# A change to a kernel

A Trainium2 kernel in raw Bass. Each change is traced through the code before it is run; then its result is given, and at the end why.

## The inputs

From the reference program:

~~~python
kernel_name = 'mk_conv_seq_d4_conv_nhwc384_r4_cfc780'
~~~

The reference program's inputs, by name, type and shape:

~~~text
x: float32 [16, 56, 56, 96]
L0_conv_mask_matrix: float32 [1024, 1, 49, 49]
L0_conv_norm1_scale: float32 [96]
L0_conv_norm1_bias: float32 [96]
L0_conv_qkv_w: float32 [96, 288]
L0_conv_qkv_b: float32 [288]
L0_conv_rel_bias_table: float32 [169, 12]
L0_conv_proj_w: float32 [96, 96]
L0_conv_proj_b: float32 [96]
L0_conv_norm2_scale: float32 [96]
L0_conv_norm2_bias: float32 [96]
L0_conv_mlp_w1: float32 [96, 384]
L0_conv_mlp_b1: float32 [384]
L0_conv_mlp_w2: float32 [384, 96]
L0_conv_mlp_b2: float32 [96]
L1_conv_norm1_w: float32 [96]
L1_conv_norm1_b: float32 [96]
L1_conv_qkv_w: float32 [96, 288]
L1_conv_qkv_b: float32 [288]
L1_conv_rel_bias_table: float32 [169, 12]
L1_conv_proj_w: float32 [96, 96]
L1_conv_proj_b: float32 [96]
L1_conv_norm2_w: float32 [96]
L1_conv_norm2_b: float32 [96]
L1_conv_mlp_w1: float32 [96, 384]
L1_conv_mlp_b1: float32 [384]
L1_conv_mlp_w2: float32 [384, 96]
L1_conv_mlp_b2: float32 [96]
L2_conv_norm1_w: float32 [96]
L2_conv_norm1_b: float32 [96]
L2_conv_qkv_w: float32 [288, 96]
L2_conv_qkv_b: float32 [288]
L2_conv_rel_bias_table: float32 [169, 12]
L2_conv_proj_w: float32 [96, 96]
L2_conv_proj_b: float32 [96]
L2_conv_norm2_w: float32 [96]
L2_conv_norm2_b: float32 [96]
L2_conv_fc1_w: float32 [384, 96]
L2_conv_fc1_b: float32 [384]
L2_conv_fc2_w: float32 [96, 384]
L2_conv_fc2_b: float32 [96]
L3_conv_ln1_g: float32 [96]
L3_conv_ln1_b: float32 [96]
L3_conv_qkv_w: float32 [96, 288]
L3_conv_qkv_b: float32 [288]
L3_conv_proj_w: float32 [96, 96]
L3_conv_proj_b: float32 [96]
L3_conv_rpb_table: float32 [169, 4]
L3_conv_ln2_g: float32 [96]
L3_conv_ln2_b: float32 [96]
L3_conv_fc1_w: float32 [96, 384]
L3_conv_fc1_b: float32 [384]
L3_conv_ln3_g: float32 [384]
L3_conv_ln3_b: float32 [384]
L3_conv_fc2_w: float32 [384, 96]
L3_conv_fc2_b: float32 [96]
~~~

## The kernel

This version passes the check below. Parts that the changes do not touch are left out, as marked.

~~~python
import numpy as np
import concourse.bass as bass
from concourse import mybir
from contextlib import ExitStack
F32 = mybir.dt.float32
ALU = mybir.AluOpType
ACT = mybir.ActivationFunctionType
AX = mybir.AxisListType
B, H, W, C = 16, 56, 56, 96
WS, SHIFT = 7, 3
N = WS * WS
NWR = H // WS
PAIRS_IMG = NWR * NWR // 2
ROW2 = 64
TOK = ROW2 + WS * WS
PAIR = 2 * N
IMGS = 4
GROUPS = B // IMGS
NP = IMGS * PAIRS_IMG
QUAD = 4
NQ = NP // QUAD
HID = 4 * C
HC = HID // 128
LAYERS = 4
EPS = 1e-5
HEADS = [12, 12, 12, 4]
KEYROW = 4 * N
TABLE = 2 * WS - 1
HALF = 54
SQUARES = 4 * QUAD * PAIR
SHIFTS = (3 * 12 + 4) * N
FIRST = 3 * PAIRS_IMG
GRP = 32
P = 128
def names(l):
    if l == 0:
        k = ["norm1_scale", "norm1_bias", "qkv_w", "qkv_b", "rel_bias_table", "proj_w", "proj_b",
             "norm2_scale", "norm2_bias", "mlp_w1", "mlp_b1", "mlp_w2", "mlp_b2"]
    elif l == 1:
        k = ["norm1_w", "norm1_b", "qkv_w", "qkv_b", "rel_bias_table", "proj_w", "proj_b",
             "norm2_w", "norm2_b", "mlp_w1", "mlp_b1", "mlp_w2", "mlp_b2"]
    elif l == 2:
        k = ["norm1_w", "norm1_b", "qkv_w", "qkv_b", "rel_bias_table", "proj_w", "proj_b",
             "norm2_w", "norm2_b", "fc1_w", "fc1_b", "fc2_w", "fc2_b"]
    else:
        k = ["ln1_g", "ln1_b", "qkv_w", "qkv_b", "rpb_table", "proj_w", "proj_b",
             "ln2_g", "ln2_b", "fc1_w", "fc1_b", "fc2_w", "fc2_b"]
    roles = ["g1", "b1", "wqkv", "bqkv", "table", "wp", "bp", "g2", "b2", "w1", "c1", "w2", "c2"]
    return {r: f"L{l}_conv_{n}" for r, n in zip(roles, k)}
class Unit:
    def __init__(self, index, count, offset=0, pairs=0, pair_count=None):
        self.base, self.count, self.offset = index, count, offset
        self.pairs, self.pair_count = pairs, pair_count
        self.static = isinstance(index, int)
    def __add__(self, d):
        return Unit(self.base, self.count, self.offset + d, self.pairs, self.pair_count)
    def __sub__(self, d):
        return self + -d
    def pair(self, d):
        return Unit(self.pairs, self.pair_count, self.offset * QUAD + d)
    @property
    def index(self):
        return self.base + self.offset
    @property
    def done(self):
        return self.count + self.offset + 1
# ... lines 67 to 77 left out
    mask = np.where(win[:, None] != win[:, :, None], -100.0, 0.0).astype(np.float32)
# ... lines 79 to 81 left out
        m[ROW2:ROW2 + N, v] = mask[2 * (v // 2) + v % 2]
    c["mask4"] = m.reshape(P, 4 * N)
    return c
def build(nc, d, x_in, out):
    ctx = ExitStack()
    with ctx:
        def sb(name, shape):
            return ctx.enter_context(nc.sbuf_tensor(name, shape, F32))
        def sem(name):
            return ctx.enter_context(nc.semaphore(name))
        x = sb("x", [PAIR, 2 * NP, C])
        mask0 = sb("mask0", [TOK, 2, QUAD, N])
# ... lines 94 to 97 left out
        neghalf = sb("neghalf", [PAIR, QUAD])
# ... lines 99 to 106 left out
        ident = sb("ident", [P, P])
        kmask = sb("kmask", [C, 4])
        average = sb("average", [PAIR, PAIR])
        wqkv = sb("wqkv", [C + 1, LAYERS * 3 * C + 2 * (P - C)])
        wp = sb("wp", [C + 1, LAYERS, C])
        w1 = sb("w1", [C + 1, LAYERS, HID])
        w2 = sb("w2", [P, LAYERS, HC, C])
        c2 = sb("c2", [P, LAYERS, C])
        gb = sb("gb", [C, LAYERS, 4])
        gb3 = sb("gb3", [P, 2, HC])
        w3 = sb("w3", [P, HC, C + 1])
        bias = [sb(f"bias{l}", [P, 1 if l == 0 else 4, HEADS[l] * N]) for l in range(LAYERS)]
        xn = sb("xn", [PAIR, QUAD, C])
        hT = sb("hT", [C + 1, QUAD, 2, N])
        QT = sb("QT", [P, 2, QUAD, PAIR])
        room = sb("room", [P, 2 * QUAD * 2 * KEYROW])
        S = sb("S", [TOK, 2, 12 * N])
        mx = sb("mx", [TOK, 2, 12])
        PT = sb("PT", [PAIR, 4, 6, 2, N])
        Vd = sb("Vd", [PAIR, QUAD, 2, HALF])
        Vbd = sb("Vbd", [PAIR, 2, QUAD, 2, 2, HALF])
        rec = sb("rec", [TOK, QUAD * 12])
        Ot = sb("Ot", [TOK, QUAD, C])
        OT = sb("OT", [C + 1, QUAD, PAIR])
        xn4 = sb("xn4", [PAIR, 2, QUAD, C])
        h4 = sb("h4", [C + 1, 2, QUAD, PAIR])
        G = sb("G", [P, 2, HC, QUAD * PAIR])
# ... lines 134 to 146 left out
        mask4 = G[:, 0, 0, 0:4 * N].rearrange("p (a b) -> p a b", a=4)
        ps = ctx.enter_context(nc.psum_tensor("ps", [P, 8, 512], F32))
        s_const = sem("const_loaded")
        s_braw = sem("bias_raw_loaded")
        s_braw0 = sem("first_bias_raw_loaded")
        s_bsec = sem("bias_raw_copied")
        s_tab = sem("bias_tables_ready")
        s_memset = sem("pads_set")
        s_x = sem("x_loaded")
        s_x0 = sem("first_images_loaded")
        s_const2 = sem("third_layer_loaded")
        s_next = sem("next_group_loaded")
        s_out = sem("x_stored")
        s_fin = sem("group_finished")
# ... lines 161 to 167 left out
        s_mask = [sem("mask_even_loaded"), sem("mask_odd_loaded")]
# ... lines 169 to 196 left out
        PT_BANK = [3, 3, 3, 4]
        O_BANK, Z_BANK, X_BANK = 5, 6, 7
# ... lines 199 to 201 left out
        LAYER_WAITS = LAYERS * NP
        LAYER_QUADS = LAYERS * NQ
        RSTD_PHASES = 2 * LAYERS - 2
        def quad_steps(eng, base, body, full=4, first=0, last=NQ):
            skew, unroll = 2, 2
            pbase = base * QUAD if isinstance(base, int) else eng.snap(base * QUAD)
            for i in range(first - skew, first + full):
                body(Unit(0, base, i, 0, pbase), i, lambda d: first <= i + d < last)
            with eng.Fori(first + full, last - skew - unroll + 1, unroll) as r:
                n = eng.snap(base + r)
                r4 = eng.snap(r * QUAD)
                n4 = eng.snap(pbase + r4)
                nc.disable_value_cache = False
                for j in range(unroll):
                    body(Unit(r, n, j, r4, n4), j, lambda d: True)
                nc.disable_value_cache = True
            for i in range(last - skew, last + skew + 1):
                body(Unit(0, base, i, 0, pbase), i, lambda d: first <= i + d < last)
        def held_steps(eng, base):
            pbase = base * QUAD if isinstance(base, int) else eng.snap(base * QUAD)
            def step(body, i, **more):
                body(Unit(0, base, i, 0, pbase), i, lambda d: 0 <= i + d < NQ, **more)
            return step
        def rolled_steps(eng, base, body, last=NQ - 2):
            first, unroll = 4, 2
            pbase = eng.snap(base * QUAD)
            with eng.Fori(first, last - unroll + 1, unroll) as r:
                n = eng.snap(base + r)
                r4 = eng.snap(r * QUAD)
                n4 = eng.snap(pbase + r4)
                nc.disable_value_cache = False
                for j in range(unroll):
                    body(Unit(r, n, j, r4, n4), j, lambda d: True)
                nc.disable_value_cache = True
        def mlp_into_attention(of_mlp, mlp, of_att, attend):
            of_mlp(mlp, NQ - 2)
            of_att(attend, -2)
            of_mlp(mlp, NQ - 1)
            of_att(attend, -1, slots=(0, 1))
            of_mlp(mlp, NQ)
            of_att(attend, -1, slots=(2, 3))
            of_mlp(mlp, NQ + 1)
        def attention_into_mlp(of_att, attend, of_mlp, mlp):
            of_att(attend, NQ - 2)
            of_att(attend, NQ - 1)
            of_mlp(mlp, -2)
            of_att(attend, NQ, slots=(0, 1, 2))
            of_mlp(mlp, -1)
            of_att(attend, NQ, slots=(3,))
            of_mlp(mlp, 0)
            of_att(attend, NQ + 1)
            of_att(attend, NQ + 2)
            for i in range(1, 4):
                of_mlp(mlp, i)
        def fill(eng, layer):
            base, attend, _, enter, norm, _ = layer(0, 0)
            enter()
            norm()
            for i in (-2, -1):
                held_steps(eng, base)(attend, i)
# ... lines 262 to 283 left out
        def images_of(part):
            return (slice(0, IMGS - 1), slice(IMGS - 1, IMGS), slice(0, IMGS))[part]
        def norm_index(g, k, part):
            return g * 4 + 2 * k + part % 2
        def norm_bank(k, part):
            return X_BANK if k == 1 and part == 0 else O_BANK
        def early(l, i):
            return i.static and i.index < 0
        def turned_at(l, i):
            bank = (4 if i.index == -1 else 0) if early(l, i) else X_BANK
            return ps[0:C, bank, 0:QUAD * PAIR]
        def keys_at(l, i):
            return ps[0:P, 1 if early(l, i) else X_BANK, 0:QUAD * PAIR]
        def queries_at(l, i):
            return ps[0:P, 0 if early(l, i) else Z_BANK, 0:QUAD * PAIR]
        def qkv_at(l, j):
            wide = C if HEADS[l] == 12 else P
            return l * 3 * C + j * wide
        def values_of(t, nh, b):
            width = C // nh + 1
            return t[:, :, b * width:(b + 1) * width]
        def outputs_of(nh):
            width = 2 * (C // nh) + 2
            return ps[0:TOK, O_BANK, 0:QUAD * width * nh // 2].rearrange("p (j b n) -> p j b n", j=QUAD, n=width)
        def stand(eng):
            eng.sem_inc(s_stand, 1)
        def waits(eng):
            def wait(s, p):
                if not (p.static and p.index < 0):
                    eng.wait_ge(s, p.done)
            return wait
        def runs(first, last):
            A = NWR
            for r in range(WS):
                if r + SHIFT < WS:
                    rows = [(slice(first * A, last * A), first * H + r + SHIFT)]
                else:
                    rows = [(slice(m * A, m * A + A - 1), m * H + r + SHIFT) for m in range(first, last)]
                    rows.append((slice(first * A + A - 1, last * A, A), first * H + r + SHIFT - WS))
                for a, row in rows:
                    for w in range(2):
                        for j in range(4):
                            cut = WS if w == 0 else WS - SHIFT
                            q = N * w + WS * r
                            col = WS * (2 * j + w) + SHIFT
                            yield slice(q, q + cut), a, j, row, col
                            if w:
                                yield slice(q + cut, q + WS), a, j, row, (col + cut) % W
        def tokens(eng, g, store, s, first=0, last=IMGS, turn=0, turns=1):
            dram = out if store else x_in
            rows_of = x[:, bass.ds((g % 2) * NP, NP), :].rearrange("p (a j) c -> p a j c", j=4)
            for n, (q, a, j, row, col) in enumerate(runs(first, last)):
                if n % turns != turn:
                    continue
                step = a.step or 1
                count = len(range(a.start, a.stop, step))
                far = bass.AP(dram.tensor, g * (IMGS * H * W * C) + (row * W + col) * C,
                              [[C, q.stop - q.start], [step * WS * W * C, count], [1, C]])
                near = rows_of[q, a, j, :]
                dst, src = (far, near) if store else (near, far)
                eng.dma_start(dst, src).then_inc(s, 16)
        def mask_quad(sp, g, q, slot):
            for w in range(2):
                src = bass.AP(d["L0_conv_mask_matrix"].tensor,
                              (g * NP + q * QUAD) * (2 * N * N) + w * N * N,
                              [[N, N], [2 * N * N, QUAD], [1, N]])
                sp.dma_start(mask0[ROW2 * w:ROW2 * w + N, slot, :, :], src).then_inc(s_mask[slot], 16)
        TOK_DMAS = len(list(runs(0, IMGS)))
        HALF_DMAS = len(list(runs(0, IMGS // 2)))
        n_const, n_const2 = [0], [0]
        def load(eng, dst, src):
            eng.dma_start(dst, src).then_inc(s_const, 16)
            n_const[0] += 16
        def load_weights(eng, l, load):
            k = names(l)
            def row(name):
                return d[k[name]].rearrange("(a n) -> a n", a=1)
            def col(name):
                return d[k[name]].rearrange("(n a) -> n a", a=1)
            dh = C // HEADS[l]
            for rows, src in ((slice(0, C), d[k["wqkv"]]), (slice(C, C + 1), row("bqkv"))):
                for j in range(2):
                    dst, part = wqkv[rows, qkv_at(l, j):qkv_at(l, j + 1)], src[:, C * j:C * (j + 1)]
                    if HEADS[l] == 4:
                        dst = dst.rearrange("c (h n) -> c h n", n=GRP)[:, :, 0:dh]
                        part = part.rearrange("c (h n) -> c h n", n=dh)
                    load(eng, dst, part)
                for a in range(2):
                    at = qkv_at(l, 2) + a * (C // 2)
                    load(eng, wqkv[rows, at:at + C // 2].rearrange("c (t n) -> c t n", n=dh),
                         src[:, 2 * C:3 * C].rearrange("c (t a n) -> c t a n", a=2, n=dh)[:, :, a, :])
            load(eng, wp[0:C, l, :], d[k["wp"]])
            load(eng, wp[C:C + 1, l, :], row("bp"))
            load(eng, w1[0:C, l, :], d[k["w1"]])
            load(eng, w1[C:C + 1, l, :], row("c1"))
            load(eng, w2[:, l, :, :], d[k["w2"]].rearrange("(c p) n -> p c n", p=P))
            load(eng, c2[:, l, :], row("c2").to_broadcast([P, C]))
            for j, n in enumerate(("g1", "b1", "g2", "b2")):
                load(eng, gb[:, l, j:j + 1], col(n))
        def stage(l):
            return room[:, 12 * N * l:12 * N * l + HEADS[l] * N]
        def load_bias(eng, l, loaded):
            nh = HEADS[l]
            for r in range(WS):
                staged = stage(l)[WS * r:WS * (r + 1), :].rearrange("p (h a b) -> p h a b", h=nh, a=WS)
                for rk in range(WS):
                    src = bass.AP(d[names(l)["table"]].tensor, (r + rk) * TABLE,
                                  [[1, WS], [TABLE * TABLE, nh], [1, WS]])
                    eng.dma_start(staged[:, :, rk, :], src).then_inc(loaded, 16)
        @block.sync
        def _(sp):
            nc.disable_value_cache = True
            tokens(sp, 0, False, s_x0, 0, IMGS // 2, turn=0, turns=2)
            tokens(sp, 0, False, s_x, IMGS // 2, IMGS, turn=0, turns=2)
            load(sp, ident[:, :], d["ident"])
            load(sp, kmask[:, :], d["kmask"])
            load(sp, average[:, :], d["average"])
            sp.wait_ge(s_memset, 1)
            for l in (0, 3):
                load_weights(sp, l, load)
            for j, n in enumerate(("L3_conv_ln3_g", "L3_conv_ln3_b")):
                for c in range(HC):
                    load(sp, gb3[:, j, c:c + 1], d[n][P * c:P * (c + 1)].rearrange("(n a) -> n a", a=1))
            load(sp, mask4[:, :, :].rearrange("p a b -> p (a b)"), d["mask4"])
            for q in range(2):
                mask_quad(sp, 0, q, q)
            for g in range(GROUPS):
                for l in range(LAYERS):
# ... lines 412 to 439 left out
                    if l == 1 and g + 1 < GROUPS:
                        if g > 0:
                            sp.wait_ge(s_out, g * (16 * TOK_DMAS))
                        tokens(sp, g + 1, False, s_x)
                    if l == 2:
                        if g + 1 < GROUPS:
                            sp.wait_ge(s_x, (g + 1) * (16 * TOK_DMAS) + 16 * HALF_DMAS)
                        sp.sem_inc(s_next, 1)
            sp.wait_ge(m_res, GROUPS * LAYER_QUADS - NQ // 2)
            stand(sp)
            tokens(sp, GROUPS - 1, True, s_out, 0, IMGS // 2)
            sp.wait_ge(s_fin, GROUPS)
            tokens(sp, GROUPS - 1, True, s_out, IMGS // 2, IMGS, turn=0, turns=2)
            sp.wait_ge(s_out, (GROUPS - 1) * (16 * TOK_DMAS) + 2 * 16 * HALF_DMAS)
            stand(sp)
        @block.gpsimd
        def _(pool):
            for t in (mask0, room, Vbd):
                pool.memset(t[:], 0.0)
            for t in (hT, OT, h4):
                pool.memset(t[:], 1.0)
            for l in range(LAYERS):
                pool.memset(bias[l][:], 0.0)
            pool.memset(wqkv[:, qkv_at(LAYERS - 1, 0):qkv_at(LAYERS - 1, 2)].rearrange("p (h n) -> p h n", n=GRP)[:, :, C // 4:GRP], 0.0)
            pool.memset(eps[:], EPS)
            pool.memset(negone[:], -1.0)
            pool.memset(neghalf[:], -0.5).then_inc(s_memset, 1)
            pool.wait_ge(s_memset, 1)
            for l in range(1, LAYERS):
                load_bias(pool, l, s_braw)
            def pool_load(eng, dst, src):
                eng.dma_start(dst, src).then_inc(s_const2, 16)
                n_const2[0] += 16
            load_weights(pool, 2, pool_load)
            pool.wait_ge(s_braw, 16 * (LAYERS - 1) * WS * WS)
            pool.wait_ge(s_braw0, 16 * WS * WS)
            for l in range(LAYERS):
                pool.dma_start(stage(l)[ROW2:ROW2 + N, :], stage(l)[0:N, :]).then_inc(s_bsec, 16)
            def layer(l, g):
                xb = 0 if isinstance(g, int) else pool.snap((g % 2) * NP, min_val=0, max_val=NP)
                base = 0 if isinstance(g, int) else pool.snap(g * LAYER_QUADS + l * NQ)
                def image_rstd(group, k, part):
                    of = images_of(part)
                    pool.wait_ge(s_nm, norm_index(group, k, part) + 1)
                    pool.tensor_tensor(irstd[:, of], ivar[:, of], neghalf[:, of], ALU.pow).then_inc(s_pow, 1)
                def norm():
                    image_rstd(0, 0, 2)
                    pool.wait_ge(s_pow, 1)
                    pool.sem_inc(s_pow, 1)
                def mean_count(first):
                    count = g * NQ + first.index // QUAD + 1
                    return count if first.static else pool.snap(count)
                def token_rstd(first, phase):
                    count = (g * RSTD_PHASES + phase) * NQ
                    count = count + first.index // QUAD if first.static else pool.snap(count + first.index // QUAD)
                    four = bass.ds(first.index, QUAD)
                    pool.tensor_tensor(rstd[:, four], mv[:, four, 1], eps[:, :], ALU.add).then_inc(s_ve, 1)
                    pool.wait_ge(s_ve, count + 1)
                    stand(pool)
                    pool.tensor_tensor(rstd[:, four], rstd[:, four], neghalf[:, :], ALU.pow).then_inc(s_rstd, 1)
                    if l == LAYERS - 1:
                        minus = mean_count(first)
                        pool.tensor_tensor(nmr[:, four], mv[:, four, 0], negone[:, :], ALU.mult).then_inc(l_neg, 1)
                        pool.wait_ge(s_rstd, count + 1)
                        pool.wait_ge(l_neg, minus)
                        stand(pool)
# ... lines 506 to 508 left out
                def masked(quad, j, s):
                    if s == 0:
                        loaded = (g * NQ + quad.index - j % 2 + 2) * 16
                        pool.wait_ge(s_mask[j % 2], loaded if quad.static else pool.snap(loaded))
                    masks_of = mask0[:, j % 2, s, :].unsqueeze(1).to_broadcast([TOK, 12, N])
                    pool.tensor_tensor(masked_bias[:, s % 2, :, :],
                                       bias[0][0:TOK, 0, :].rearrange("p (h k) -> p h k", k=N), masks_of,
                                       ALU.add).then_inc(a_mb, 1)
# ... lines 517 to 555 left out
                def enter():
                    if l == 0:
                        pool.sem_inc(a_xc, NQ)
                mwait = waits(pool)
                def mlp(i, j0, on):
# ... lines 561 to 565 left out
                    if on(1):
# ... lines 567 to 569 left out
                        b = c2[0:PAIR, l, :].unsqueeze(1).to_broadcast([PAIR, QUAD, C])
                        pool.tensor_tensor(v, v, b, ALU.add).then_inc(m_c2, 1)
                    if l < LAYERS - 1 and on(-2):
                        mwait(m_mv, i - 2)
                        token_rstd(Unit((i - 2).index * QUAD, None), 2 * l)
                    if l == LAYERS - 1 and on(0):
                        pool.wait_ge(l_sq, g * NQ + i.index + 1)
                        mwait(m_w2, i - 2)
                        pool.tensor_tensor(Gs[:, s, :], G2[:, 0, :], G2[:, 1, :], ALU.add).then_inc(l_half, 1)
                        pool.wait_ge(l_half, g * NQ + i.index + 1)
                        pool.tensor_tensor(Gs[:, s, :], Gs[:, s, :], G2[:, 2, :], ALU.add).then_inc(l_sum, 1)
                    if l == LAYERS - 1 and on(-1):
                        o = (s + 1) % 2
# ... lines 583 to 593 left out
        def _(act):
            tokens(act, 0, False, s_x0, 0, IMGS // 2, turn=1, turns=2)
            tokens(act, 0, False, s_x, IMGS // 2, IMGS, turn=1, turns=2)
            act.wait_ge(s_memset, 1)
            load_bias(act, 0, s_braw0)
            load_weights(act, 1, load)
            act.wait_ge(s_const, n_const[0])
            act.wait_ge(s_const2, n_const2[0])
            def layer(l, g):
                xb = 0 if isinstance(g, int) else act.snap((g % 2) * NP, min_val=0, max_val=NP)
                base = 0 if isinstance(g, int) else act.snap(g * LAYER_QUADS + l * NQ)
# ... lines 605 to 607 left out
                def attend(i, j, on, slots=range(QUAD)):
                    o = (j + 1) % 2
                    def key_slot(a):
                        return act.activation(
                            Kbd[:, o, :, :, a, :].rearrange("p j w n -> p (j w) n"),
                            keys_at(l, i)[0:C, :].rearrange("p (g n) -> p g n", n=N), ACT.Copy, scale=kmask[:, a:a + 1])
                    for s in slots:
                        if l == 0 and s == 0 and on(2):
# ... lines 616 to 622 left out
                            act.activation(xn[:, :, :], x[:, bass.ds(xb + ahead.index * QUAD, QUAD), :],
                                           ACT.Identity, bias=nmr[:, at], scale=vpe[:, at]).then_inc(a_xn, 1)
                        e = (s + 1) % 2
                        prior = i.pair(s - 1)
# ... lines 627 to 666 left out
                def mlp(i, j0, on):
                    s = j0 % 2
                    if on(1):
# ... lines 670 to 672 left out
                        act.activation(h4[0:C, t, :, :].rearrange("p a b -> p (a b)"),
                                       ps[0:C, t, 0:QUAD * PAIR], ACT.Identity,
                                       bias=gb[:, l, 3:4], scale=gb[:, l, 2:3]).then_inc(m_h, 1)
                    if l == LAYERS - 1 and i.static and i.index == -2:
                        act.wait_ge(l_nmr, lbase + NQ // 2)
# ... lines 678 to 690 left out
                    if on(0):
                        mwait(m_w1, i)
                        mwait(m_w2, i - 2)
                        func = ACT.Gelu_apprx_tanh if l == 0 else ACT.Gelu
                        act.activation(G[:, s, :, :], ps[:, 2:2 + HC, 0:QUAD * PAIR], func).then_inc(m_g, 1)
                        if l == LAYERS - 1:
                            mwait(m_g, i)
# ... lines 698 to 702 left out
            with act.Fori(0, GROUPS) as g:
                all_layers(act, layer, g)
            act.wait_ge(s_fin, GROUPS)
            tokens(act, GROUPS - 1, True, s_out, IMGS // 2, IMGS, turn=1, turns=2)
        @block.tensor
        def _(pe):
            pe.wait_ge(s_const, n_const[0])
            pe.wait_ge(s_const2, n_const2[0])
            pe.wait_ge(s_memset, 1)
            pe.wait_ge(s_w3, 1)
            for c in range(HC):
                pe.matmul(ps[:, 0, 0:C], share3, w3[:, c, 0:C], start=(c == 0), stop=(c == HC - 1))
# ... lines 715 to 719 left out
            def layer(l, g):
# ... lines 721 to 725 left out
                def busy(bank, times, wide=512):
                    for _ in range(times):
                        pe.matmul(ps[:, bank, 512 - wide:512], ident[:, :], w2[:, :, :, :].rearrange("p l c n -> p (l c n)")[:, 0:wide], start=True, stop=True)
                def average_of(group, k, part, n):
                    of = images_of(part)
                    pe.wait_ge(s_avg, norm_index(group, k, part) * 4 + 2 * n + 1)
                    pe.matmul(ps[0:PAIR, norm_bank(k, part), of], average[:, :], isum[:, of],
                              start=True, stop=True).then_inc(s_avg, 1)
                def norm():
                    for n in range(2):
                        busy(2, 4)
                        average_of(0, 0, 2, n)
                def attend(i, j, on, slots=range(QUAD)):
                    t, o = j % 2, (j + 1) % 2
                    def project(dst, which):
                        at = slice(qkv_at(l, which), qkv_at(l, which + 1))
                        return pe.matmul(dst[0:at.stop - at.start, :], wqkv[:, at],
                                         hT[:, :, :, :].rearrange("p j w n -> p (j w n)"), start=True, stop=True)
# ... lines 744 to 861 left out
                def first(p, t, bank):
                    mwait(m_xn, p)
                    for j in range(QUAD):
                        last = pe.transpose(ps[0:C, bank, PAIR * j:PAIR * (j + 1)], xn4[:, t, j, :], ident[0:PAIR, 0:PAIR])
                    last.then_inc(m_t, 1)
# ... lines 867 to 894 left out
        def _(dve):
            def stats(u, half, at, n, t, bn):
                stand(dve)
                for j in range(n):
                    last = dve.bn_stats(bst[:, t, j, :], x[:, half + (at + j), :])
                last.then_inc(bn, 1)
            def aggregate(u, n, t, bn, ag):
                dve.wait_ge(bn, u.done)
                stand(dve)
                for j in range(n):
                    last = dve.bn_aggr(agg[:, t, j, :], bst[:, t, j, :])
                last.then_inc(ag, 1)
            def keep(u, at, n, t, ag, kept):
                dve.wait_ge(ag, u.done)
                dve.tensor_copy(mv[:, bass.ds(at, n), :], agg[:, t, 0:n, :]).then_inc(kept, 1)
            def all_stats(u, half, at, n, t, bn, ag, kept):
                stats(u, half, at, n, t, bn)
                aggregate(u, n, t, bn, ag)
                keep(u, at, n, t, ag, kept)
            def load_stats(i, j, on):
                if on(0):
                    stats(i, 0, i.index * QUAD, QUAD, j % 2, x_bn)
                if on(-1):
                    aggregate(i - 1, QUAD, (j + 1) % 2, x_bn, x_agg)
                    keep(i - 1, (i - 1).index * QUAD, QUAD, (j + 1) % 2, x_agg, x_mv)
            dve.wait_ge(s_x0, 16 * HALF_DMAS)
            quad_steps(dve, 0, load_stats, 2, 0, NQ // 2)
            dve.wait_ge(s_x, 16 * HALF_DMAS)
            quad_steps(dve, 0, load_stats, 2, NQ // 2, NQ)
            dve.wait_ge(s_memset, 1)
            dve.wait_ge(s_const, n_const[0])
            dve.wait_ge(s_const2, n_const2[0])
            dve.memset(share3, 1.0 / HID)
            dve.memset(w3[:, :, C], 1.0 / HID)
            for c in range(HC):
# ... lines 930 to 934 left out
            dve.tensor_tensor(w3[:, :, 0:C], w3[:, :, 0:C], ps[:, 0, 0:C].unsqueeze(1).to_broadcast([P, HC, C]),
                              ALU.subtract)
            dve.tensor_tensor(c2[:, LAYERS - 1, :], c2[:, LAYERS - 1, :], ps[:, 1, 0:C], ALU.add).then_inc(s_w3, 1)
            dve.wait_ge(s_braw, 16 * (LAYERS - 1) * WS * WS)
            dve.wait_ge(s_braw0, 16 * WS * WS)
            dve.wait_ge(s_bsec, 16 * LAYERS)
            for l in range(LAYERS):
                nh = HEADS[l]
                for v in range(1 if l == 0 else 4):
                    for w in range(2):
                        r = slice(ROW2 * w, ROW2 * w + N)
                        dst = bias[l][r, v, :].rearrange("p (h k) -> p h k", k=N)
                        src = stage(l)[r, :].rearrange("p (h k) -> p h k", k=N)[:, :, ::-1]
                        if l == 0:
                            last = dve.tensor_copy(dst, src)
                        else:
                            last = dve.tensor_tensor(dst, src, mask4[r, v, :].unsqueeze(1).to_broadcast([N, nh, N]),
                                                     ALU.add)
                last.then_inc(s_tab, 1)
            dve.wait_ge(s_tab, LAYERS)
            def layer(l, g):
                known_group = isinstance(g, int)
                xb = 0 if known_group else dve.snap((g % 2) * NP, min_val=0, max_val=NP)
# ... lines 958 to 965 left out
                def image_views(part):
                    of = images_of(part)
                    means = mv[:, :, 0].rearrange("p (i a) -> p i a", i=IMGS)[:, of, :]
                    dev = vpe[:, :].rearrange("p (i a) -> p i a", i=IMGS)[:, of, :]
                    pairs = slice(of.start * PAIRS_IMG, of.stop * PAIRS_IMG)
                    imb = imean[:, of].unsqueeze(2).to_broadcast([PAIR, of.stop - of.start, PAIRS_IMG])
                    return of, means, dev, pairs, imb
                def image_sums(group, k, part):
                    of, means, _, _, _ = image_views(part)
                    done = FIRST // QUAD if part == 0 else NQ
                    if k:
                        dve.wait_ge(a_mv, base + done)
                    else:
                        dve.wait_ge(x_mv, group * NQ + done)
                    stand(dve)
                    dve.reduce_sum(isum[:, of], means, axis=AX.X).then_inc(s_avg, 1)
                def image_squares(group, k, part):
                    of, means, dev, pairs, imb = image_views(part)
                    at, ch = norm_index(group, k, part) * 4, norm_index(group, k, part) * 6
                    dve.wait_ge(s_avg, at + 2)
                    stand(dve)
                    dve.tensor_copy(imean[:, of], ps[0:PAIR, norm_bank(k, part), of]).then_inc(s_chain, 1)
# ... lines 988 to 999 left out
                def image_var(group, k, part):
                    of, means, _, _, imb = image_views(part)
                    dve.wait_ge(s_avg, norm_index(group, k, part) * 4 + 4)
                    stand(dve)
                    dve.tensor_scalar(ivar[:, of], ps[0:PAIR, norm_bank(k, part), of], EPS, None,
                                      ALU.add).then_inc(s_nm, 1)
                    dve.tensor_copy(means, imb).then_inc(s_chain, 1)
                def image_scale(group, k, part):
                    of, _, dev, pairs, _ = image_views(part)
                    dve.wait_ge(s_pow, norm_index(group, k, part) + 1)
                    stand(dve)
                    dve.tensor_copy(dev, irstd[:, of].unsqueeze(2).to_broadcast(
                        [PAIR, of.stop - of.start, PAIRS_IMG])).then_inc(s_chain, 1)
                    dve.wait_ge(s_chain, norm_index(group, k, part) * 6 + 6)
                    stand(dve)
                    if k == 0:
                        dve.scalar_tensor_tensor(nmr[:, pairs], mv[:, pairs, 0], -1.0, vpe[:, pairs], ALU.mult,
                                                 ALU.mult).then_inc(s_nmr, 1)
                    stand(dve)
                def norm():
                    image_sums(0, 0, 2)
                    image_squares(0, 0, 2)
                    image_var(0, 0, 2)
                    image_scale(0, 0, 2)
                    dve.wait_ge(s_nmr, 1)
                    for s, n in ((s_avg, 4), (s_chain, 6), (s_nm, 1), (s_nmr, 1)):
                        dve.sem_inc(s, n)
                scale = vpe if l == 0 else rstd
                def normed(dst, p):
                    return dve.tensor_scalar(dst, x[:, xb + p, :], mv[:, p, 0:1], scale[:, bass.ds(p, 1)],
                                             ALU.subtract, ALU.mult)
                Ops = outputs_of(nh)
                def enter():
                    if l not in (0, 3):
                        return
                    dve.memset(Vd[:, :, :, 0:blocks * (dh + 1)].rearrange("p j a (t n) -> p (j a) t n", n=dh + 1)[:, :, :, dh],
                               1.0).then_inc(s_vones, 1)
                def clear():
                    dve.memset(ps[:, O_BANK, :], 1.0).then_inc(s_ones, 1)
                    dve.wait_ge(s_ones, g * LAYERS + l + 1)
                    stand(dve)
# ... lines 1041 to 1105 left out
                def mlp(i, j0, on):
# ... lines 1107 to 1166 left out
                    if not last_layer and on(-1):
# ... lines 1168 to 1171 left out
                        dve.tensor_tensor(v, ps[0:PAIR, 6 + o, 0:QUAD * C].rearrange("p (a c) -> p a c", c=C), v,
                                          ALU.add).then_inc(m_res, 1)
                        mwait(m_res, p)
                        all_stats(p, xb, p.index * QUAD, QUAD, 2 + o, m_bn, m_agg, m_mv)
# ... lines 1176 to 1195 left out
_CONST = constants()
def kernel(**inputs):
# ... lines 1198 to 1201 left out
    def give(name, a):
        a = np.ascontiguousarray(a)
        arrays[name + "_dram"] = a
        d[name] = nc.dram_tensor(name + "_dram", a.shape, mybir.dt.from_np(a.dtype), kind="ExternalInput").ap()
    for name, a in inputs.items():
        a = np.asarray(a)
        if name.endswith("_table"):
            a = a.T
        if name in ("L2_conv_qkv_w", "L2_conv_proj_w", "L2_conv_fc1_w", "L2_conv_fc2_w"):
            a = a.T
        give(name, a)
    for name, a in _CONST.items():
        give("k_" + name, a)
        d[name] = d.pop("k_" + name)
    out = nc.dram_tensor("out_0_dram", (B, H, W, C), F32, kind="ExternalOutput").ap()
    build(nc, d, d["x"], out)
    r = _run(nc, [arrays], core_ids=[0])
    return r.results[0]["out_0_dram"]
~~~

## The check

Each version is built for the chip and then run in the instruction-level simulator with its race detector on. The run must end, and the outputs must be finite and agree with the reference within bounds. A version can fail by a data race, a semaphore race, a deadlock, NaN or inf, wrong values, a read of memory that it has not written, or a refusal by the build. The simulator fills memory that was never written with NaN and refuses most reads of bytes that still belong to an earlier tile.

## Change 1, to the kernel above

~~~diff
--- before.py
+++ after.py
@@ -82,6 +82,51 @@
         m[ROW2:ROW2 + N, v] = mask[2 * (v // 2) + v % 2]
     c["mask4"] = m.reshape(P, 4 * N)
     return c
+def index_of_bias():
+    at = np.stack(np.meshgrid(np.arange(WS), np.arange(WS), indexing="ij")).reshape(2, -1)
+    rel = at[:, :, None] - at[:, None, :] + WS - 1
+    return rel[0] * TABLE + rel[1]
+def to_windows(x):
+    x = np.roll(x, (-SHIFT, -SHIFT), axis=(1, 2)).reshape(GROUPS, IMGS, NWR, WS, 4, 2, WS, C)
+    return x.transpose(0, 5, 3, 6, 1, 2, 4, 7).reshape(GROUPS, PAIR, NP * C)
+def from_windows(y):
+    y = y.reshape(GROUPS, 2, WS, WS, IMGS, NWR, 4, C).transpose(0, 4, 5, 2, 6, 1, 3, 7)
+    return np.roll(y.reshape(B, H, W, C), (SHIFT, SHIFT), axis=(1, 2))
+def packed(inputs):
+    out = {"x": to_windows(inputs["x"])}
+    m = inputs["L0_conv_mask_matrix"].reshape(B * PAIRS_IMG, 2, N, N).transpose(1, 2, 0, 3)
+    out["mask"] = m.reshape(2, N, B * PAIRS_IMG * N)
+    qkv, p, m1, m2, last, gains, bias = [], [], [], [], [], [], []
+    for l in range(LAYERS):
+        w = {r: inputs[n] for r, n in names(l).items()}
+        if l == 2:
+            w = {r: a.T if r in ("wqkv", "wp", "w1", "w2") else a for r, a in w.items()}
+        full = np.concatenate([w["wqkv"], w["bqkv"][None]])
+        dh = C // HEADS[l]
+        for j in range(2):
+            part = full[:, C * j:C * (j + 1)]
+            if HEADS[l] == 4:
+                part = np.pad(part.reshape(C + 1, 4, dh), ((0, 0), (0, 0), (0, GRP - dh))).reshape(C + 1, P)
+            qkv.append(part)
+        v = full[:, 2 * C:].reshape(C + 1, HEADS[l] // 2, 2, dh)
+        qkv.append(v.transpose(0, 2, 1, 3).reshape(C + 1, C))
+        p.append(np.concatenate([w["wp"], w["bp"][None]]))
+        m1.append(np.concatenate([w["w1"], w["c1"][None]]))
+        m2.append(w["w2"].reshape(HC, P, C).transpose(1, 0, 2).reshape(P, HC * C))
+        last.append(w["c2"])
+        gains += [w["g1"], w["b1"], w["g2"], w["b2"]]
+        t = w["table"][index_of_bias()].transpose(0, 2, 1).reshape(N, HEADS[l] * N)
+        rows = np.zeros((P, HEADS[l] * N), np.float32)
+        rows[0:N], rows[ROW2:ROW2 + N] = t, t
+        bias.append(rows)
+    out["wqkv"] = np.concatenate(qkv, axis=1)
+    out["wp"], out["w1"], out["w2"] = (np.concatenate(a, axis=1) for a in (p, m1, m2))
+    out["c2"] = np.concatenate(last)[None]
+    out["gb"] = np.stack(gains, axis=1)
+    out["gb3"] = np.concatenate([inputs[n].reshape(HC, P).T for n in ("L3_conv_ln3_g", "L3_conv_ln3_b")], axis=1)
+    out["bias0"] = bias[0]
+    out["bias"] = np.concatenate(bias[1:], axis=1)
+    return out
 def build(nc, d, x_in, out):
     ctx = ExitStack()
     with ctx:
@@ -148,13 +193,11 @@
         ps = ctx.enter_context(nc.psum_tensor("ps", [P, 8, 512], F32))
         s_const = sem("const_loaded")
         s_braw = sem("bias_raw_loaded")
-        s_braw0 = sem("first_bias_raw_loaded")
-        s_bsec = sem("bias_raw_copied")
         s_tab = sem("bias_tables_ready")
         s_memset = sem("pads_set")
         s_x = sem("x_loaded")
+        s_maskpad = sem("mask_pads_set")
         s_x0 = sem("first_images_loaded")
-        s_const2 = sem("third_layer_loaded")
         s_next = sem("next_group_loaded")
         s_out = sem("x_stored")
         s_fin = sem("group_finished")
@@ -312,99 +355,40 @@
                 if not (p.static and p.index < 0):
                     eng.wait_ge(s, p.done)
             return wait
-        def runs(first, last):
-            A = NWR
-            for r in range(WS):
-                if r + SHIFT < WS:
-                    rows = [(slice(first * A, last * A), first * H + r + SHIFT)]
-                else:
-                    rows = [(slice(m * A, m * A + A - 1), m * H + r + SHIFT) for m in range(first, last)]
-                    rows.append((slice(first * A + A - 1, last * A, A), first * H + r + SHIFT - WS))
-                for a, row in rows:
-                    for w in range(2):
-                        for j in range(4):
-                            cut = WS if w == 0 else WS - SHIFT
-                            q = N * w + WS * r
-                            col = WS * (2 * j + w) + SHIFT
-                            yield slice(q, q + cut), a, j, row, col
-                            if w:
-                                yield slice(q + cut, q + WS), a, j, row, (col + cut) % W
         def tokens(eng, g, store, s, first=0, last=IMGS, turn=0, turns=1):
             dram = out if store else x_in
-            rows_of = x[:, bass.ds((g % 2) * NP, NP), :].rearrange("p (a j) c -> p a j c", j=4)
-            for n, (q, a, j, row, col) in enumerate(runs(first, last)):
-                if n % turns != turn:
+            for image in range(first, last):
+                if image % turns != turn:
                     continue
-                step = a.step or 1
-                count = len(range(a.start, a.stop, step))
-                far = bass.AP(dram.tensor, g * (IMGS * H * W * C) + (row * W + col) * C,
-                              [[C, q.stop - q.start], [step * WS * W * C, count], [1, C]])
-                near = rows_of[q, a, j, :]
+                at = slice(image * PAIRS_IMG, (image + 1) * PAIRS_IMG)
+                far = dram[g, :, at.start * C:at.stop * C]
+                near = x[:, (g % 2) * NP + at.start:(g % 2) * NP + at.stop, :].rearrange("p a c -> p (a c)")
                 dst, src = (far, near) if store else (near, far)
                 eng.dma_start(dst, src).then_inc(s, 16)
         def mask_quad(sp, g, q, slot):
             for w in range(2):
-                src = bass.AP(d["L0_conv_mask_matrix"].tensor,
-                              (g * NP + q * QUAD) * (2 * N * N) + w * N * N,
-                              [[N, N], [2 * N * N, QUAD], [1, N]])
-                sp.dma_start(mask0[ROW2 * w:ROW2 * w + N, slot, :, :], src).then_inc(s_mask[slot], 16)
-        TOK_DMAS = len(list(runs(0, IMGS)))
-        HALF_DMAS = len(list(runs(0, IMGS // 2)))
-        n_const, n_const2 = [0], [0]
+                at = (g * NP + q * QUAD) * N
+                src = d["mask"][w, :, bass.ds(at, QUAD * N)]
+                sp.dma_start(mask0[ROW2 * w:ROW2 * w + N, slot, :, :].rearrange("p a b -> p (a b)"), src).then_inc(s_mask[slot], 16)
+        TOK_DMAS = IMGS
+        HALF_DMAS = IMGS // 2
+        n_const = [0]
         def load(eng, dst, src):
             eng.dma_start(dst, src).then_inc(s_const, 16)
             n_const[0] += 16
-        def load_weights(eng, l, load):
-            k = names(l)
-            def row(name):
-                return d[k[name]].rearrange("(a n) -> a n", a=1)
-            def col(name):
-                return d[k[name]].rearrange("(n a) -> n a", a=1)
-            dh = C // HEADS[l]
-            for rows, src in ((slice(0, C), d[k["wqkv"]]), (slice(C, C + 1), row("bqkv"))):
-                for j in range(2):
-                    dst, part = wqkv[rows, qkv_at(l, j):qkv_at(l, j + 1)], src[:, C * j:C * (j + 1)]
-                    if HEADS[l] == 4:
-                        dst = dst.rearrange("c (h n) -> c h n", n=GRP)[:, :, 0:dh]
-                        part = part.rearrange("c (h n) -> c h n", n=dh)
-                    load(eng, dst, part)
-                for a in range(2):
-                    at = qkv_at(l, 2) + a * (C // 2)
-                    load(eng, wqkv[rows, at:at + C // 2].rearrange("c (t n) -> c t n", n=dh),
-                         src[:, 2 * C:3 * C].rearrange("c (t a n) -> c t a n", a=2, n=dh)[:, :, a, :])
-            load(eng, wp[0:C, l, :], d[k["wp"]])
-            load(eng, wp[C:C + 1, l, :], row("bp"))
-            load(eng, w1[0:C, l, :], d[k["w1"]])
-            load(eng, w1[C:C + 1, l, :], row("c1"))
-            load(eng, w2[:, l, :, :], d[k["w2"]].rearrange("(c p) n -> p c n", p=P))
-            load(eng, c2[:, l, :], row("c2").to_broadcast([P, C]))
-            for j, n in enumerate(("g1", "b1", "g2", "b2")):
-                load(eng, gb[:, l, j:j + 1], col(n))
+        STAGED = sum(HEADS[1:]) * N
         def stage(l):
-            return room[:, 12 * N * l:12 * N * l + HEADS[l] * N]
-        def load_bias(eng, l, loaded):
-            nh = HEADS[l]
-            for r in range(WS):
-                staged = stage(l)[WS * r:WS * (r + 1), :].rearrange("p (h a b) -> p h a b", h=nh, a=WS)
-                for rk in range(WS):
-                    src = bass.AP(d[names(l)["table"]].tensor, (r + rk) * TABLE,
-                                  [[1, WS], [TABLE * TABLE, nh], [1, WS]])
-                    eng.dma_start(staged[:, :, rk, :], src).then_inc(loaded, 16)
+            return room[:, sum(HEADS[1:l]) * N:sum(HEADS[1:l + 1]) * N]
         @block.sync
         def _(sp):
             nc.disable_value_cache = True
             tokens(sp, 0, False, s_x0, 0, IMGS // 2, turn=0, turns=2)
             tokens(sp, 0, False, s_x, IMGS // 2, IMGS, turn=0, turns=2)
-            load(sp, ident[:, :], d["ident"])
-            load(sp, kmask[:, :], d["kmask"])
             load(sp, average[:, :], d["average"])
-            sp.wait_ge(s_memset, 1)
-            for l in (0, 3):
-                load_weights(sp, l, load)
-            for j, n in enumerate(("L3_conv_ln3_g", "L3_conv_ln3_b")):
-                for c in range(HC):
-                    load(sp, gb3[:, j, c:c + 1], d[n][P * c:P * (c + 1)].rearrange("(n a) -> n a", a=1))
-            load(sp, mask4[:, :, :].rearrange("p a b -> p (a b)"), d["mask4"])
+            load(sp, w1[:, :, :].rearrange("p l n -> p (l n)"), d["w1"])
+            load(sp, c2[:, :, :].rearrange("p l n -> p (l n)"), d["c2"].to_broadcast([P, LAYERS * C]))
+            load(sp, gb3[:, :, :].rearrange("p j c -> p (j c)"), d["gb3"])
+            sp.wait_ge(s_maskpad, 1)
             for q in range(2):
                 mask_quad(sp, 0, q, q)
             for g in range(GROUPS):
@@ -454,27 +438,10 @@
             stand(sp)
         @block.gpsimd
         def _(pool):
-            for t in (mask0, room, Vbd):
-                pool.memset(t[:], 0.0)
-            for t in (hT, OT, h4):
-                pool.memset(t[:], 1.0)
-            for l in range(LAYERS):
-                pool.memset(bias[l][:], 0.0)
-            pool.memset(wqkv[:, qkv_at(LAYERS - 1, 0):qkv_at(LAYERS - 1, 2)].rearrange("p (h n) -> p h n", n=GRP)[:, :, C // 4:GRP], 0.0)
             pool.memset(eps[:], EPS)
             pool.memset(negone[:], -1.0)
             pool.memset(neghalf[:], -0.5).then_inc(s_memset, 1)
-            pool.wait_ge(s_memset, 1)
-            for l in range(1, LAYERS):
-                load_bias(pool, l, s_braw)
-            def pool_load(eng, dst, src):
-                eng.dma_start(dst, src).then_inc(s_const2, 16)
-                n_const2[0] += 16
-            load_weights(pool, 2, pool_load)
-            pool.wait_ge(s_braw, 16 * (LAYERS - 1) * WS * WS)
-            pool.wait_ge(s_braw0, 16 * WS * WS)
-            for l in range(LAYERS):
-                pool.dma_start(stage(l)[ROW2:ROW2 + N, :], stage(l)[0:N, :]).then_inc(s_bsec, 16)
+            pool.wait_ge(s_memset, 2)
             def layer(l, g):
                 xb = 0 if isinstance(g, int) else pool.snap((g % 2) * NP, min_val=0, max_val=NP)
                 base = 0 if isinstance(g, int) else pool.snap(g * LAYER_QUADS + l * NQ)
@@ -594,11 +561,17 @@
         def _(act):
             tokens(act, 0, False, s_x0, 0, IMGS // 2, turn=1, turns=2)
             tokens(act, 0, False, s_x, IMGS // 2, IMGS, turn=1, turns=2)
-            act.wait_ge(s_memset, 1)
-            load_bias(act, 0, s_braw0)
-            load_weights(act, 1, load)
+            load(act, ident[:, :], d["ident"])
+            load(act, kmask[:, :], d["kmask"])
+            load(act, wqkv[:, :], d["wqkv"])
+            load(act, gb[:, :, :].rearrange("p l j -> p (l j)"), d["gb"])
+            load(act, wp[:, :, :].rearrange("p l n -> p (l n)"), d["wp"])
+            load(act, w2[:, :, :, :].rearrange("p l c n -> p (l c n)"), d["w2"])
+            load(act, bias[0][:, 0, :], d["bias0"])
+            load(act, mask4[:, :, :].rearrange("p a b -> p (a b)"), d["mask4"])
+            act.dma_start(room[:, 0:STAGED], d["bias"]).then_inc(s_braw, 16)
             act.wait_ge(s_const, n_const[0])
-            act.wait_ge(s_const2, n_const2[0])
+            act.wait_ge(s_memset, 2)
             def layer(l, g):
                 xb = 0 if isinstance(g, int) else act.snap((g % 2) * NP, min_val=0, max_val=NP)
                 base = 0 if isinstance(g, int) else act.snap(g * LAYER_QUADS + l * NQ)
@@ -707,8 +680,7 @@
         @block.tensor
         def _(pe):
             pe.wait_ge(s_const, n_const[0])
-            pe.wait_ge(s_const2, n_const2[0])
-            pe.wait_ge(s_memset, 1)
+            pe.wait_ge(s_memset, 2)
             pe.wait_ge(s_w3, 1)
             for c in range(HC):
                 pe.matmul(ps[:, 0, 0:C], share3, w3[:, c, 0:C], start=(c == 0), stop=(c == HC - 1))
@@ -917,13 +889,15 @@
                 if on(-1):
                     aggregate(i - 1, QUAD, (j + 1) % 2, x_bn, x_agg)
                     keep(i - 1, (i - 1).index * QUAD, QUAD, (j + 1) % 2, x_agg, x_mv)
+            dve.memset(mask0[:], 0.0).then_inc(s_maskpad, 1)
+            for t in (hT, OT, h4):
+                dve.memset(t[:], 1.0)
+            dve.memset(Vbd[:], 0.0).then_inc(s_memset, 1)
             dve.wait_ge(s_x0, 16 * HALF_DMAS)
             quad_steps(dve, 0, load_stats, 2, 0, NQ // 2)
             dve.wait_ge(s_x, 16 * HALF_DMAS)
             quad_steps(dve, 0, load_stats, 2, NQ // 2, NQ)
-            dve.wait_ge(s_memset, 1)
             dve.wait_ge(s_const, n_const[0])
-            dve.wait_ge(s_const2, n_const2[0])
             dve.memset(share3, 1.0 / HID)
             dve.memset(w3[:, :, C], 1.0 / HID)
             for c in range(HC):
@@ -935,23 +909,15 @@
             dve.tensor_tensor(w3[:, :, 0:C], w3[:, :, 0:C], ps[:, 0, 0:C].unsqueeze(1).to_broadcast([P, HC, C]),
                               ALU.subtract)
             dve.tensor_tensor(c2[:, LAYERS - 1, :], c2[:, LAYERS - 1, :], ps[:, 1, 0:C], ALU.add).then_inc(s_w3, 1)
-            dve.wait_ge(s_braw, 16 * (LAYERS - 1) * WS * WS)
-            dve.wait_ge(s_braw0, 16 * WS * WS)
-            dve.wait_ge(s_bsec, 16 * LAYERS)
-            for l in range(LAYERS):
+            dve.wait_ge(s_braw, 16)
+            for l in range(1, LAYERS):
                 nh = HEADS[l]
-                for v in range(1 if l == 0 else 4):
-                    for w in range(2):
-                        r = slice(ROW2 * w, ROW2 * w + N)
-                        dst = bias[l][r, v, :].rearrange("p (h k) -> p h k", k=N)
-                        src = stage(l)[r, :].rearrange("p (h k) -> p h k", k=N)[:, :, ::-1]
-                        if l == 0:
-                            last = dve.tensor_copy(dst, src)
-                        else:
-                            last = dve.tensor_tensor(dst, src, mask4[r, v, :].unsqueeze(1).to_broadcast([N, nh, N]),
-                                                     ALU.add)
-                last.then_inc(s_tab, 1)
-            dve.wait_ge(s_tab, LAYERS)
+                for v in range(4):
+                    last = dve.tensor_tensor(bias[l][:, v, :].rearrange("p (h k) -> p h k", k=N),
+                                             stage(l).rearrange("p (h k) -> p h k", k=N),
+                                             mask4[:, v, :].unsqueeze(1).to_broadcast([P, nh, N]), ALU.add)
+            last.then_inc(s_tab, 1)
+            dve.wait_ge(s_tab, 1)
             def layer(l, g):
                 known_group = isinstance(g, int)
                 xb = 0 if known_group else dve.snap((g % 2) * NP, min_val=0, max_val=NP)
@@ -1203,17 +1169,12 @@
         a = np.ascontiguousarray(a)
         arrays[name + "_dram"] = a
         d[name] = nc.dram_tensor(name + "_dram", a.shape, mybir.dt.from_np(a.dtype), kind="ExternalInput").ap()
-    for name, a in inputs.items():
-        a = np.asarray(a)
-        if name.endswith("_table"):
-            a = a.T
-        if name in ("L2_conv_qkv_w", "L2_conv_proj_w", "L2_conv_fc1_w", "L2_conv_fc2_w"):
-            a = a.T
+    for name, a in packed({k: np.asarray(a) for k, a in inputs.items()}).items():
         give(name, a)
     for name, a in _CONST.items():
         give("k_" + name, a)
         d[name] = d.pop("k_" + name)
-    out = nc.dram_tensor("out_0_dram", (B, H, W, C), F32, kind="ExternalOutput").ap()
+    out = nc.dram_tensor("out_0_dram", (GROUPS, PAIR, NP * C), F32, kind="ExternalOutput").ap()
     build(nc, d, d["x"], out)
     r = _run(nc, [arrays], core_ids=[0])
-    return r.results[0]["out_0_dram"]
+    return from_windows(np.asarray(r.results[0]["out_0_dram"]))
~~~

### Trace

1. The diff, in order.
 - Host side: `index_of_bias`, `to_windows`, `from_windows` and `packed` arrive.
 - Semaphores: `s_braw0`, `s_bsec` and `s_const2` go; `s_maskpad` arrives.
 - `tokens` makes one DMA per image; `mask_quad` slices `d["mask"]`; `TOK_DMAS` = 4, `HALF_DMAS` = 2.
 - `stage(l)` is repacked to 1372 columns of `room`.
 - SP loads `average`, `w1`, `c2`, `gb3`, then waits on `s_maskpad`.
 - Pool loses its large memsets, its loads and the copies; it waits `s_memset` 2.
 - ACT gains eight `load` calls plus one DMA on `s_braw`.
 - PE waits `s_memset` 2.
 - DVE memsets `mask0`, `hT`, `OT`, `h4`, `Vbd`, and builds the bias tables for layers 1 to 3 on all partitions; `s_tab` now reaches 1.
 - `kernel` gives the packed arrays and unpacks the output.

2. Does the window packing match the old DMAs? After the roll by -3, the axes are G, img, a(8), r(7), j(4), w(2), c(7), C. Transpose (0,5,3,6,1,2,4,7) gives G, w, r, c, img, a, j, C. So partition = 49w+7r+c and pair = 32*img+4a+j. The old code had `q = N * w + WS * r` and `"p (a j) c"`, row 7a+r+3 and column 7(2j+w)+3, both wrapping. These are equal. `from_windows` applies (0,4,5,2,6,1,3,7) to G,w,r,c,img,a,j,C, giving G,img,a,r,j,w,c,C, then rolls by +3. That is the exact inverse.

3. Token counts. Group 0: SP turn 0 takes image 0 and ACT turn 1 takes image 1, so `s_x0` ends at 32 = 16*`HALF_DMAS`. Images 2 and 3 put `s_x` at 32. Group g+1 adds 64, and SP waits for (g+1)*64+32: 96 at g=0, 224 at g=2, each the full total issued. The last group stores images 0 and 1 from SP, 2 from SP and 3 from ACT; 3*64+64 = 256 equals the final wait. Each image is 98 rows of 3072 contiguous floats on both sides. The columns for group 1, image 3 are 224 to 256, within `2 * NP` = 256.

4. Mask source. The host array is (2, 49, 512*49), with axes w, row, pair, key. `at = (g * NP + q * QUAD) * N` starts at the right pair and covers 4 pairs by 49 keys. At g=3, q=31 it ends at (384+124+4)*49 = 25088, the array's end. The destination is 49 rows from 0 or from 64, 196 floats. Two DMAs per quad give 32, which pool's (0-0+2)*16 expects. The later calls are among the omitted SP lines; the addressed elements equal the old ones for any q.

5. Weight packing. Layers 0 to 2 give 3*288 = 864 columns; layer 3 gives 128+128+96 = 352; the sum 1216 equals 4*288+64. Layer 3 parts start at 864, 992 and 1120, as `qkv_at` with wide 128 gives. Padding 24 to 32 puts zeros where the removed pool memset did, bias row included. V is split (t, a, n) and reordered (a, t, n), as the two old copies did. `w2` becomes p,(l c n); `gb` is l,j; `gb3` is j,c (128 by 6). L2's four matrices are still transposed, and its table is not. `c2` is (1, 384), broadcast to 128 rows. Shapes agree.

6. Bias tables. Old: staged row (r,c), key (rk,ck) held table[(r+rk)*13+c+ck], and the reversal made key (rk,ck) use 6-rk, 6-ck. New: `rel` = query minus key + 6, the same index. The transpose gives query, head, key. Rows are copied at 0 and 64, with other rows zero. `stage` offsets are 0, 588 and 1176, ending at 1372 = `STAGED`. The DVE add uses three [128, nh, 49] views in SBUF starting at partition 0, legal for that engine. `mask4` is loaded over all 128 partitions.

7. Does a consumer of `s_const` see a short count? SP's body runs first with 4 loads, ACT then adds 8, and the wait value is read after that: 12*16 = 192. PE and DVE are built later and read 192 too. All increments are needed, so the wait cannot be met partially. `s_braw` has one DMA and waits for 16, the full count the Trainium skill's page "DMA: Bandwidth & Descriptors" asks for.

8. `s_memset` gets 1 from pool and 1 from DVE. Every printed wait is for 2, so neither increment alone meets it. DVE reaches its increment before any wait, so no cycle arises. `s_maskpad` rises from the `mask0` memset; SP waits on it before the first mask DMA, and pool reads `mask0` only after `s_mask`. The pad rows are therefore written and ordered too.

9. DVE no longer waits `s_memset`. Are its own memsets of `Vbd` or `hT` unordered with later writes by other engines? PE waits `s_memset` 2 before it computes and increments `s_avg` in `norm`; DVE's `image_squares` waits `s_avg` 2 before any attention. That closes it by a semaphore chain, not by the pipeline flush that the skill's VectorE page warns is no fence.

10. Pool reads `bias[0]` in `masked`, now written by an ACT-queued DMA, with no printed pool wait on `s_const`. DVE waits `s_const` 192, builds tables, waits `s_tab` 1, and only then runs `norm`, whose `image_var` raises `s_nm`. Pool's `image_rstd` waits `s_nm` before attending. The same chain covers pool's reads of `c2`. Closed.

11. `s_tab` fell from 4 to 1. Would another waiter for 4 hang? The only printed waiter is DVE itself. The others are ordered through `s_nm` and `s_nmr`, so none needs it; omitted lines could hold one, and that remains a small doubt.

12. `room` is no longer zeroed. DVE reads only columns 0 to 1371, all written by the DMA on 128 partitions. Attention writes all four key slots with the `kmask` scale, and `Kbd`'s slots, 2*4*2*4*49 = 3136, equal `room`'s width, so zeros there would not have outlived its own use. `QT` was never memset, so rows beyond those written were not read for 12 heads. Aliases of `room` are in omitted lines. ACT's first `xn` needs `nmr`, which `norm` produces after the table reads of `room`; its exact wait is omitted.

13. `bias[l]` memsets are gone, but `bias[0]` gets a full 128-row DMA and the others full adds for v = 0..3. `wqkv`, `wp` and `w1` rows 0 to 96 arrive whole. The ones rows of `hT`, `OT` and `h4` come from DVE.

14. Weighing: no certain fault appears. The riskiest new access is pool's read of `bias[0]`, closed by `pool.wait_ge(s_nm, norm_index(group, k, part) + 1)` after DVE's `s_const` wait. Residual doubt lies in hidden `s_tab` waits and `room` aliases. The forecast is a pass.

Verdict before the run: it passes the check (chance of passing: 86 in 100).

### Result

The version passed the check. It also gave the right result on a Trainium2 chip.

## Why change 1 passed

A near version failed with a data race:

~~~text
RaceCondition: Single-core race (core 0)
WRITE(mask0) without proper synchronization with prior op WRITE(mask0) which is Pool instruction #8, but this WRITE is only synchronized with Pool instructions through #4. The current op is SDMA packets on HWDGE queue of SP (qSPDynamicHW) engines 0,1,2,3,4,5,6 (#6 on engine 0).
Prior Instruction I-1617 :  PL Memset out=[dt.float32@mask0_set:[[392, 113], [1, 392]]] mode=Const constant=0  update:S[pads_set]++1
[cut]
~~~

From that version to this one:

~~~diff
--- before.py
+++ after.py
@@ -197,4 +197,5 @@
         s_memset = sem("pads_set")
         s_x = sem("x_loaded")
+        s_maskpad = sem("mask_pads_set")
         s_x0 = sem("first_images_loaded")
         s_next = sem("next_group_loaded")
@@ -388,4 +389,5 @@
             load(sp, c2[:, :, :].rearrange("p l n -> p (l n)"), d["c2"].to_broadcast([P, LAYERS * C]))
             load(sp, gb3[:, :, :].rearrange("p j c -> p (j c)"), d["gb3"])
+            sp.wait_ge(s_maskpad, 1)
             for q in range(2):
                 mask_quad(sp, 0, q, q)
@@ -439,6 +441,5 @@
             pool.memset(eps[:], EPS)
             pool.memset(negone[:], -1.0)
-            pool.memset(neghalf[:], -0.5)
-            pool.memset(mask0[:], 0.0).then_inc(s_memset, 1)
+            pool.memset(neghalf[:], -0.5).then_inc(s_memset, 1)
             pool.wait_ge(s_memset, 2)
             def layer(l, g):
@@ -889,4 +890,5 @@
                     aggregate(i - 1, QUAD, (j + 1) % 2, x_bn, x_agg)
                     keep(i - 1, (i - 1).index * QUAD, QUAD, (j + 1) % 2, x_agg, x_mv)
+            dve.memset(mask0[:], 0.0).then_inc(s_maskpad, 1)
             for t in (hT, OT, h4):
                 dve.memset(t[:], 1.0)
~~~

The easiest place to break was `mask0`. The change removes SP's old `sp.wait_ge(s_memset, 1)`, which had held the first mask DMAs behind pool's memset of `mask0`. The memset is still needed for the pad rows 49 to 63, and it covers all 113 rows. The two DMAs of a quad write rows 0 to 48 and 64 to 112, so the memset and the DMAs write the same bytes.

In the near version pool did `pool.memset(mask0[:], 0.0).then_inc(s_memset, 1)`, and nothing on SP waited for it before `mask_quad(sp, 0, q, q)`. The message names exactly this pair: a Pool memset of `mask0` with `update:S[pads_set]++1`, and SDMA packets on SP's queue. It says the DMA is synchronized with Pool only through #4, while the memset is #8. A late memset could have zeroed loaded mask values; that is not run on a chip.

Here `dve.memset(mask0[:], 0.0).then_inc(s_maskpad, 1)` comes before any DVE wait, and `sp.wait_ge(s_maskpad, 1)` stands before the first mask DMA. The rule, that two writes of the same bytes need an order, comes from the message. The other removed waits are replaced by `s_memset` 2, `s_const` 192, `s_braw` 16 and the chain through `s_avg` and `s_nm`.

The trace in hindsight. The forecast was right. Step 8 decided it: the `mask0` memset raises `s_maskpad`, and SP waits on it before the first mask DMA. The closing step ranked pool's read of `bias[0]` as riskier, which steps 7 and 10 close through `s_const` 12*16 = 192 and `s_nm`. Step 12 rested partly on guesses: the definition of `Kbd` is left out, and "rows beyond those written were not read for 12 heads" is inferred from `QT` having no printed memset. The pass shows that the left-out lines hold no wait for `s_tab` 4 that hangs, and that the simulator saw no unwritten read or race through an alias of `room`.

To carry over. When a broad startup wait such as `sp.wait_ge(s_memset, 1)` is removed, list every buffer whose memset it ordered before that queue's DMAs, and find the wait that now orders each one.
